# A change to a kernel

A Trainium2 kernel in Tile for eight cores. Each change is traced through the code before it is run; then its result is given, and at the end why.

## The reference

~~~python
import numpy as np
import jax
import jax.numpy as jnp
def _softmax(x, axis=-1):
    return jax.nn.softmax(x, axis=axis)
def _gelu(x):
    return jax.nn.gelu(x, approximate=True)
def _silu(x):
    return jax.nn.silu(x)
def _sigmoid(x):
    return jax.nn.sigmoid(x)
def _layernorm(x, axis=-1, eps=1e-05):
    m = jnp.mean(x, axis=axis, keepdims=True)
    v = jnp.var(x, axis=axis, keepdims=True)
    return (x - m) / jnp.sqrt(v + eps)
def _scatter_add(tgt, idx, src, axis=0):
    return tgt.at[idx].add(src)
def _segment_sum(src, seg, n):
    return jax.ops.segment_sum(src, seg, n)
kernel_name = 'mk_xattn_ffn_d1_seqx_r2_4f4bd9'
def setup_float32(seed: int=0):
    np.random.seed(seed)
    _w = jnp.asarray
    def _rec_inputs():
        import jax
        import jax.numpy as jnp
        _rk = jax.random.key(0)
        x = -0.000125 + 0.9999 * jax.random.normal(jax.random.fold_in(_rk, 1), (8, 512, 2048), jnp.float32)
        _lenS = 512 - jax.random.randint(jax.random.fold_in(_rk, 7), (8,), 0, max(1, 512 // 4) + 1, jnp.int32)
        _lenS2 = 512 - jax.random.randint(jax.random.fold_in(_rk, 8), (8,), 0, max(1, 512 // 4) + 1, jnp.int32)
        _ctx_4096P = jax.random.normal(jax.random.fold_in(_rk, 11), (8, 16, 2048), jnp.float32)
        _ctx_4096c = jax.random.dirichlet(jax.random.fold_in(_rk, 511), 0.3 * jnp.ones((16,), jnp.float32), (8, 512))
        _ctx_4096t = jnp.einsum('bsk,bkd->bsd', _ctx_4096c, _ctx_4096P)
        _ctx_4096t = _ctx_4096t * jax.lax.rsqrt(jnp.mean(jnp.square(_ctx_4096t)) + 1e-12) * 0.953939
        ctx_4096 = -1.52775e-05 + 0.999936 * (_ctx_4096t + 0.3 * jax.random.normal(jax.random.fold_in(_rk, 611), (8, 512, 2048), jnp.float32))
        return (x, ctx_4096)
    x, ctx_4096 = _rec_inputs()
    def _L0_xattn_setup():
        import jax, jax.numpy as jnp
        import numpy as np
        H = 8
        C = 2
        def _autocorrelation(Q, K, V):
            B, L, D = Q.shape
            d = D // H
            q = Q.reshape(B, L, H, d).transpose(0, 2, 1, 3)
            k = K.reshape(B, L, H, d).transpose(0, 2, 1, 3)
            v = V.reshape(B, L, H, d).transpose(0, 2, 1, 3)
            qf = jnp.fft.fft(q, axis=2)
            kf = jnp.fft.fft(k, axis=2)
            corr = jnp.fft.ifft(qf * jnp.conj(kf), axis=2).real
            topk = int(C * np.log(L))
            w, idx = jax.lax.top_k(corr.transpose(0, 1, 3, 2), topk)
            w = jax.nn.softmax(w, axis=-1)
            pos = jnp.arange(L)[:, None]
            out = jnp.zeros_like(v)
            for i in range(topk):
                g = jnp.minimum(idx[:, :, None, :, i] + pos, L - 1)
                out = out + w[:, :, None, :, i] * jnp.take_along_axis(v, g, axis=2)
            return out.transpose(0, 2, 1, 3).reshape(B, L, D)
        key = jax.random.key(0)
        k1, k2, k3 = jax.random.split(key, 3)
        B, L, D = (16, 256, 2048)
        Q = jax.random.normal(k1, (B, L, D), dtype=jnp.float32)
        K = jax.random.normal(k2, (B, L, D), dtype=jnp.float32)
        V = jax.random.normal(k3, (B, L, D), dtype=jnp.float32)
        return {'Q': Q, 'K': K, 'V': V}
    _L0_xattn_all = _L0_xattn_setup()
    _L0_xattn_in = {k: v for k, v in _L0_xattn_all.items() if k in ()}
    del _L0_xattn_all
    def _L0_ffn_setup():
        import jax, jax.numpy as jnp
        import numpy as np
        IN_F = 2048
        OUT_F = 2048
        RANK = 8
        NUM_EXPERTS = 64
        TOP_K = 16
        ROUTER_DIM = 16
        ALPHA = 32
        SCALING = ALPHA / TOP_K
        BOTTLENECK = NUM_EXPERTS * RANK
        key = jax.random.key(0)
        ks = jax.random.split(key, 5)
        x = jax.random.normal(ks[0], (4, 2048, IN_F), dtype=jnp.float32)
        bound_a = float(np.sqrt(6.0 / IN_F))
        A_w = jax.random.uniform(ks[1], (BOTTLENECK, IN_F), jnp.float32, -bound_a, bound_a)
        B_w = jax.random.normal(ks[2], (OUT_F, BOTTLENECK), dtype=jnp.float32) * 0.02
        Wq_w = jax.random.normal(ks[3], (ROUTER_DIM, IN_F), dtype=jnp.float32) * 0.02
        keys = jax.random.normal(ks[4], (NUM_EXPERTS, ROUTER_DIM), dtype=jnp.float32) * 0.01
        return {'x': x, 'A_w': A_w, 'B_w': B_w, 'Wq_w': Wq_w, 'keys': keys}
    _L0_ffn_all = _L0_ffn_setup()
    _L0_ffn_in = {k: v for k, v in _L0_ffn_all.items() if k in ('A_w', 'B_w', 'Wq_w', 'keys')}
    del _L0_ffn_all
    return {'x': x, 'ctx_4096': ctx_4096, 'L0_ffn_A_w': _L0_ffn_in['A_w'], 'L0_ffn_B_w': _L0_ffn_in['B_w'], 'L0_ffn_Wq_w': _L0_ffn_in['Wq_w'], 'L0_ffn_keys': _L0_ffn_in['keys']}
def reference_float32(x, ctx_4096, L0_ffn_A_w, L0_ffn_B_w, L0_ffn_Wq_w, L0_ffn_keys):
    import jax
    import jax.numpy as jnp
    def _L0_xattn_ref(Q, K, V):
        import jax, jax.numpy as jnp
        import numpy as np
        H = 8
        C = 2
        def _autocorrelation(Q, K, V):
            B, L, D = Q.shape
            d = D // H
            q = Q.reshape(B, L, H, d).transpose(0, 2, 1, 3)
            k = K.reshape(B, L, H, d).transpose(0, 2, 1, 3)
            v = V.reshape(B, L, H, d).transpose(0, 2, 1, 3)
            qf = jnp.fft.fft(q, axis=2)
            kf = jnp.fft.fft(k, axis=2)
            corr = jnp.fft.ifft(qf * jnp.conj(kf), axis=2).real
            topk = int(C * np.log(L))
            w, idx = jax.lax.top_k(corr.transpose(0, 1, 3, 2), topk)
            w = jax.nn.softmax(w, axis=-1)
            pos = jnp.arange(L)[:, None]
            out = jnp.zeros_like(v)
            for i in range(topk):
                g = jnp.minimum(idx[:, :, None, :, i] + pos, L - 1)
                out = out + w[:, :, None, :, i] * jnp.take_along_axis(v, g, axis=2)
            return out.transpose(0, 2, 1, 3).reshape(B, L, D)
        return _autocorrelation(Q, K, V)
    def _L0_ffn_ref(x, A_w, B_w, Wq_w, keys):
        import jax, jax.numpy as jnp
        import numpy as np
        IN_F = 2048
        OUT_F = 2048
        RANK = 8
        NUM_EXPERTS = 64
        TOP_K = 16
        ROUTER_DIM = 16
        ALPHA = 32
        SCALING = ALPHA / TOP_K
        BOTTLENECK = NUM_EXPERTS * RANK
        q = jnp.einsum('bsd,rd->bsr', x, Wq_w)
        scores = jnp.einsum('bsr,er->bse', q, keys)
        top_vals, top_idx = jax.lax.top_k(scores, TOP_K)
        top_w = jax.nn.softmax(top_vals, axis=-1)
        gate = jnp.sum(jax.nn.one_hot(top_idx, NUM_EXPERTS, dtype=top_w.dtype) * top_w[..., None], axis=-2)
        z = jnp.einsum('bsd,nd->bsn', x, A_w)
        z = z.reshape(*z.shape[:-1], NUM_EXPERTS, RANK)
        z_gated = (z * gate[..., None]).reshape(*z.shape[:-2], BOTTLENECK)
        out = jnp.einsum('bsn,on->bso', z_gated, B_w) * SCALING
        return out
    x = x + _L0_xattn_ref(_layernorm(x, axis=-1), ctx_4096, ctx_4096)
    x = x + _L0_ffn_ref(_layernorm(x, axis=-1), L0_ffn_A_w, L0_ffn_B_w, L0_ffn_Wq_w, L0_ffn_keys)
    return x
_drawn_inputs = setup_float32
def setup_float32(seed=0):
    import zlib
    import numpy as np
    out = dict(_drawn_inputs(seed))
    spreads = {}
    factors = {}
    for name, (base, spread) in spreads.items():
        noise = np.random.default_rng([zlib.crc32(name.encode()), seed]).standard_normal(out[name].shape)
        drawn = base * np.exp(spread * noise) if base else spread * noise
        out[name] = jnp.asarray(drawn.astype(out[name].dtype))
    for name, factor in factors.items():
        out[name] = (out[name] * factor).astype(out[name].dtype)
    return out
def setup_inputs():
    return {k: jnp.asarray(v).astype(jnp.bfloat16) for k, v in setup_float32(0).items()}
def reference(**inputs):
    out = reference_float32(**{k: v.astype(jnp.float32) for k, v in inputs.items()})
    return jax.tree.map(lambda v: v.astype(jnp.bfloat16), out)
~~~

## The kernel

This version passes the check below.

~~~python
import contextlib
import ml_dtypes
import numpy as np
import concourse.bass as bass
import concourse.tile as tile
from concourse import mybir
from concourse.replica_groups import get_dma_mask_from_physical
from concourse.libnrt import PhysicalAddress, logical_to_physical_core_id
F32 = mybir.dt.float32
I32 = mybir.dt.int32
F16 = mybir.dt.float16
BF16 = mybir.dt.bfloat16
ACT = mybir.ActivationFunctionType
ALU = mybir.AluOpType
AX = mybir.AxisListType
N = 512
D = 2048
CH = ((0, 256), (512, 512), (1024, 512), (1536, 512), (256, 256))
NCH = len(CH)
RSC = 64.0
def input_shard_spec():
    return {
        "x": (("core_a", "core_b", "hbm"), None, None),
        "ctx_4096": (("core_a", "core_b", "hbm"), None, None),
    }
def _mats():
    j = np.arange(256)
    f = np.arange(256)
    th0 = 2 * np.pi * f / N
    fs = f.astype(np.float64)
    fs[0] = 256
    ths = 2 * np.pi * fs / N
    th1 = 2 * np.pi * (f + 0.5) / N
    fwd = np.stack(
        [
            np.cos(np.outer(j + 0.5, th0)),
            np.sin(np.outer(j + 0.5, ths)),
            np.cos(np.outer(j + 0.5, th1)),
            np.sin(np.outer(j + 0.5, th1)),
        ]
    )
    cn = -2 * fwd[2].sum(0)
    c0 = np.zeros(256)
    c0[0] = 512
    tau = np.concatenate([np.arange(255, -1, -1), np.arange(256, N)]) - 1.0
    ir = 2 * np.cos(np.outer(th0, tau))
    ir[0] = 1
    ii = -2 * np.sin(np.outer(ths, tau))
    ii[0] = -np.cos(np.pi * tau)
    ic = np.concatenate([ir, ii]) * 1024 / N
    u = 256.0 - np.arange(256)
    w = 32 / (2 * N)
    a1 = 2 * np.cos(np.outer(th0, u))
    a1[0] = 1
    a2 = -2 * np.sin(np.outer(th1, u))
    b1 = -2 * np.sin(np.outer(ths, u))
    b1[0] = 0
    b2 = 2 * np.cos(np.outer(th1, u))
    b1[:, 0] = 0
    b2[:, 0] = 0
    ny = np.cos(np.pi * u)
    fwd = fwd.reshape(4, 2, 128, 256).transpose(2, 0, 1, 3)
    ic = ic.reshape(4, 128, N).transpose(1, 0, 2)
    inv = np.stack([np.concatenate([a1, a2]), np.concatenate([b1, b2])]) * w
    inv = inv.reshape(2, 4, 128, 256).transpose(2, 0, 1, 3)
    rows = np.concatenate([c0, cn, ny * w])[None]
    eye = np.eye(128)
    sq = np.stack([eye, -eye], axis=1)
    sqb = np.stack([eye, eye[::-1]], axis=1)
    h = np.float16
    return (
        np.ascontiguousarray(fwd).astype(h),
        np.ascontiguousarray(ic).astype(h),
        np.ascontiguousarray(inv).astype(h),
        rows.astype(h),
        np.ascontiguousarray(sq).astype(h),
        np.ascontiguousarray(sqb).astype(ml_dtypes.bfloat16),
    )
def kernel(tc, ins, outs):
    nc = tc.nc
    x, ctx = ins["x"], ins["ctx_4096"]
    Aw, Bw, Wq, keys = (ins["L0_ffn_" + k] for k in ("A_w", "B_w", "Wq_w", "keys"))
    out = outs[0]
    V, S, T, G, Y_ = nc.vector, nc.scalar, nc.tensor, nc.gpsimd, nc.sync
    pid = Y_.partition_id()
    h_fwd, h_ic, h_inv, h_rows, h_sq, h_sqb = [nc.inline_tensor(m, name=f"cmat{i}") for i, m in enumerate(_mats())]
    with tc.sbuf_pool(name="cst", bufs=1) as cst:
        rows = cst.tile([1, 768], F16, name="rows")
        sq = cst.tile([128, 2, 128], F16, name="sq")
        sqb = cst.tile([128, 2, 128], BF16, name="sqb")
        x1 = cst.tile([128, 4, D], BF16, name="x1")
        RT = cst.tile([128, 16, 65], F16, name="RT")
        keysn = cst.tile([64, 16], BF16, name="keysn")
        keysT = cst.tile([16, 64], F16, name="keysT")
        st1 = cst.tile([128, 4, 4, 6], F32, name="st1")
        xT = cst.tile([128, 4, 16, 129], BF16, name="xT")
        avg = cst.tile([128, 128], F16, name="avg")
        am = cst.tile([128, 64], F16, name="am")
        mv1 = cst.tile([128, 4, 2], F32, name="mv1")
        mh = cst.tile([128, 4], F32, name="mh")
        rs1 = cst.tile([128, 4], F32, name="rs1")
        nb1 = cst.tile([128, 4], F32, name="nb1")
        Ib, Jb = sqb[:, 0], sqb[:, 1]
        phf = tc.sbuf_pool(name="phf", bufs=1, side="right")
        pf = phf.__enter__()
        ph1 = tc.sbuf_pool(name="ph1", bufs=1)
        p1 = ph1.__enter__()
        fwd = p1.tile([128, 4, 2, 256], F16, name="fwd")
        ic = p1.tile([128, 4, N], F16, name="ic")
        inv = p1.tile([128, 2, 4, 256], F16, name="inv")
        v511 = p1.tile([1, D], BF16, name="v511")
        cxt = []
        ci = cst.tile([128, 8], I32, name="ci")
        ci2 = cst.tile([128, 16], I32, name="ci2")
        xi = cst.tile([128, 2], I32, name="xi")
        G.iota(xi[:], pattern=[[-128, 2]], base=255, channel_multiplier=-1)
        G.iota(ci2[:], pattern=[[-1024, 2], [1, 8]], base=2032, channel_multiplier=-8)
        G.iota(ci[:], pattern=[[-512, 2], [1, 4]], base=1016, channel_multiplier=-4)
        def gather(dst, src, idx):
            G.indirect_dma_start(out=dst, out_offset=None, in_=src, in_offset=bass.IndirectOffsetOnAxis(ap=idx, axis=0))
        def load_ctx(c):
            c0, w = CH[c]
            t = pf.tile([128, 4, w], BF16, name="cx", bufs=2)
            src = ctx[0].rearrange("t (c w) -> (t c) w", w=w)
            idx, per = (ci, 4) if w == 512 else (ci2, 8)
            for a in range(2):
                n = 128 - a
                j = a * per + c0 // w
                gather(t[0:n, a], src, idx[0:n, j : j + 1])
            Y_.dma_start(out=t[127:128, 1], in_=ctx[0, 511:512, c0 : c0 + w])
            Y_.dma_start(out=t[:, 2:4], in_=ctx[0, 255:511, c0 : c0 + w].rearrange("(a p) c -> p a c", p=128))
            return t
        xmq = pf.tile([128, 2, D], BF16, name="xmq")
        Y_.dma_start(out=xmq[:, 0], in_=x[0, 256:384, :])
        Y_.dma_start(out=xmq[:, 1], in_=x[0, 384:512, :])
        gather(x1[:, 0], x[0], xi[:, 0:1])
        cxt.append(load_ctx(0))
        gather(x1[:, 1], x[0], xi[:, 1:2])
        Y_.dma_start(out=rows[:], in_=h_rows[:, :])
        Y_.dma_start(out=v511[:], in_=ctx[0, 511:512, :])
        Y_.dma_start(out=keysn[:], in_=keys[:, :])
        Y_.dma_start(out=sq[:], in_=h_sq[:, :, :])
        for o in range(2):
            Y_.dma_start(out=fwd[:, 2 * o : 2 * o + 2], in_=h_fwd[:, 2 * o : 2 * o + 2])
        cxt.append(load_ctx(1))
        Y_.dma_start(out=ic[:], in_=h_ic[:, :, :])
        Y_.dma_start(out=inv[:], in_=h_inv[:, :, :, :])
        Y_.dma_start(out=x1[0:1, 2], in_=x[0, 511:512, :])
        Y_.dma_start(out=x1[1:128, 2], in_=x[0, 256:383, :])
        Y_.dma_start(out=x1[:, 3], in_=x[0, 383:511, :])
        Y_.dma_start(out=sqb[:], in_=h_sqb[:, :, :])
        wqn = xT[0:16, 3]
        Y_.dma_start(out=wqn[:, :, 0:128], in_=Wq[:, :].rearrange("r (a b) -> r a b", b=128))
        G.memset(mh[:], -0.5)
        G.memset(avg[:], 1.0 / 64)
        G.memset(xT[:, 0, :, 128:129], 1.0)
        G.memset(RT[:, :, 64:65], 1.0)
        pp = tc.psum_pool(name="pp", bufs=1, reuse_waits="tile")
        ps = pp.__enter__()
        def dft(dst, tag, ring, part, src, cs, scale, corr=None):
            m = 2 * ring + part
            def step(f):
                p = ps.tile([128, cs.stop - cs.start], F32, name=tag, bufs=2)
                fs = slice(f * 128, (f + 1) * 128)
                last = corr is None or (ring == 0 and f == 1)
                for k in range(2):
                    T.matmul(p[:], fwd[:, m, k, fs], src[:, k], start=(k == 0), stop=(k == 1 and last))
                if not last:
                    T.matmul(p[:], rows[0:1, 256 * ring + f * 128 : 256 * ring + (f + 1) * 128], v511[0:1, cs], start=False, stop=True)
                S.activation(dst[:, f], p[:], ACT.Copy, scale=scale)
            return [lambda: step(0), lambda: step(1)]
        def half(eng, tag, dst, a, b, c, d, add):
            t = (pf if tag == "ptmp" else p1).tile([128, 2, dst.shape[-1]], F16, name=tag, bufs=2)
            eng.tensor_mul(dst, a, b)
            eng.tensor_mul(t[:], c, d)
            (eng.tensor_add if add else eng.tensor_sub)(dst, dst, t[:])
        def xq(s):
            return x1[:, s] if s < 2 else xmq[:, s - 2]
        kk, Ps, cko = {}, {}, {}
        def keo(c):
            w, t = CH[c][1], cxt[c]
            ke = pf.tile([128, 2, w], F16, name="ke", bufs=2)
            ko = pf.tile([128, 2, w], F16, name="ko", bufs=2)
            E = V if c == 1 else G
            E.tensor_add(ke[:], t[:, 2:4], t[:, 0:2])
            E.tensor_sub(ko[:], t[:, 2:4], t[:, 0:2])
            cko[c] = ke, ko
        def kdft(c):
            c0, w = CH[c]
            cs = slice(c0, c0 + w)
            ke, ko = cko[c]
            kh = p1.tile([128, 9, w], F16, name="kh", bufs=3)
            Cp, Ck, Sk, Cn, Sn = kh[:, 0:3:2], kh[:, 1:3], kh[:, 3:5], kh[:, 5:7], kh[:, 7:9]
            kk[c] = Ck, Sk, Cp, Cn, Sn
            def fix():
                G.tensor_copy(kh[:, 0], kh[:, 1])
                G.tensor_copy(kh[0:1, 0], kh[0:1, 3])
                G.memset(kh[0:1, 3], 0.0)
            cc = dft(Ck, "mf", 0, 0, ke, cs, 1 / 32, corr=True)
            ss = dft(Sk, "mf", 0, 1, ko, cs, 1 / 32)
            s0 = ss[0]
            ss[0] = lambda: (s0(), fix())
            return cc + ss + dft(Cn, "mf", 1, 0, ke, cs, 1 / 32, corr=True) + dft(Sn, "mf", 1, 1, ko, cs, 1 / 32)
        def qpre(c):
            c0, w = CH[c]
            cs = slice(c0, c0 + w)
            qn = pf.tile([128, 4, w], F16, name="qn", bufs=1)
            for s in range(4):
                if c > 1 and s > 1:
                    S.activation(qn[:, s], xq(s)[:, cs], ACT.Identity, bias=nb1[:, s : s + 1], scale=rs1[:, s : s + 1])
                else:
                    V.tensor_scalar(qn[:, s], xq(s)[:, cs], rs1[:, s : s + 1], nb1[:, s : s + 1], ALU.mult, ALU.add)
            qe = pf.tile([128, 2, w], F16, name="qe", bufs=2)
            qo = pf.tile([128, 2, w], F16, name="qo", bufs=2)
            V.tensor_add(qe[:], qn[:, 2:4], qn[:, 0:2])
            ei = (V if c < 2 else G).tensor_sub(qo[:], qn[:, 2:4], qn[:, 0:2])
            qh = pf.tile([128, 2, 2, w], F16, name="qh", bufs=2)
            cko[c] = qe, qo, qh
            return ei
        def qdft(c):
            c0, w = CH[c]
            cs = slice(c0, c0 + w)
            qe, qo, qh = cko[c]
            return dft(qh[:, 0], "mf", 0, 0, qe, cs, 1 / 32) + dft(qh[:, 1], "mf", 0, 1, qo, cs, 1 / 32)
        def qprod(c):
            Ck, Sk, Cp, Cn, Sn = kk[c]
            qh = cko[c][2]
            P = p1.tile([128, 2, 2, CH[c][1]], F16, name="P", bufs=2)
            Ps[c] = P
            return [
                lambda: half(V, "ptmp", P[:, 0], qh[:, 0], Ck, qh[:, 1], Sk, True),
                lambda: half(V, "ptmp", P[:, 1], qh[:, 0], Sk, qh[:, 1], Cp, False),
            ]
        wts, tst = {}, {}
        def corr(c, i):
            cp = ps.tile([128, N], F32, name="cp", bufs=3)
            tst[c, i] = cp
            for k in range(4):
                T.matmul(cp[:], Ps[c][:, k // 2, k % 2, i * 128 : i * 128 + 128], ic[:, k], start=(k == 0), stop=(k == 3))
        def top(c, i):
            cp = tst[c, i]
            m16 = p1.tile([128, 16], F32, name="m16", bufs=3)
            scr = p1.tile([128, N], F32, name="scr", bufs=2)
            nb = p1.tile([128, 2], F32, name="sm", bufs=3)
            ew = p1.tile([128, N], F16, name="ew", bufs=3)
            V.max(m16[:, 0:8], cp[:])
            V.tensor_scalar(nb[:, 0:1], m16[:, 0:1], -1.0, None, ALU.mult)
            V.match_replace(scr[:], m16[:, 0:8], cp[:], -3.0e38)
            S.activation(ew[:], cp[:], ACT.Exp, bias=nb[:, 0:1])
            V.max(m16[:, 8:16], scr[:])
            tst[c, i] = cp, ew, m16, nb[:, 1:2]
        def maskw(c, i):
            cp, ew, m16, lz = tst[c, i]
            sg = p1.tile([128, N], F16, name="sg", bufs=3)
            dg = p1.tile([128, 2, 128], F16, name="dg", bufs=3)
            V.scalar_tensor_tensor(sg[:], cp[:], m16[:, 11:12], ew[:], ALU.is_ge, ALU.mult, accum_out=lz)
            V.reciprocal(lz, lz)
            S.activation(dg[:], sq[:], ACT.Copy, scale=lz)
            tst[c, i] = sg, dg
        def flip(c, i):
            sg, dg = tst[c, i]
            if i == 0:
                wts[c] = p1.tile([128, 4, CH[c][1]], F16, name="wt", bufs=2)
            wp = ps.tile([128, 4, 128], F32, name="wp", bufs=1)
            for o in range(2):
                for a in range(2):
                    M = sg[:, 256 + a * 128 : 384 + a * 128]
                    F = sg[:, a * 128 : a * 128 + 128]
                    T.matmul(wp[:, 2 * o + a], M, dg[:, 0], start=True, stop=False)
                    T.matmul(wp[:, 2 * o + a], F, dg[:, o], start=False, stop=True)
            S.activation(wts[c][:, :, i * 128 : i * 128 + 128], wp[:], ACT.Copy)
        bk = {}
        def wdft(c):
            c0, w = CH[c]
            cs = slice(c0, c0 + w)
            wt = wts[c]
            wh = p1.tile([128, 4, 2, w], F16, name="wh", bufs=2)
            bk[c] = wh
            r = []
            t2 = "mf" if c == NCH - 1 else "mb"
            for ring in (1, 0):
                r += dft(wh[:, 2 * ring], "mb", ring, 0, wt[:, 0:2], cs, 1.0)
                r += dft(wh[:, 2 * ring + 1], t2, ring, 1, wt[:, 2:4], cs, 1.0)
            return r
        def yprod(c):
            w = CH[c][1]
            Ck, Sk, Cp, Cn, Sn = kk[c]
            wh = bk[c]
            Y = p1.tile([128, 4, 2, w], F16, name="Y", bufs=2)
            bk[c] = Y
            zt = p1.tile([128, 2, w], F16, name="gtmp", bufs=2)
            return [
                lambda: G.tensor_mul(Y[:, 1], Cn, wh[:, 3]),
                lambda: half(V, "ytmp", Y[:, 3], Cn, wh[:, 2], Sn, wh[:, 3], True),
                lambda: G.tensor_mul(zt[:], Sn, wh[:, 2]),
                lambda: half(V, "ytmp", Y[:, 2], Cp, wh[:, 1], Sk, wh[:, 0], False),
                lambda: G.tensor_sub(Y[:, 1], Y[:, 1], zt[:]),
                lambda: half(V, "ytmp", Y[:, 0], Ck, wh[:, 0], Sk, wh[:, 1], True),
            ]
        def inverse(c):
            c0, w = CH[c]
            Y = bk[c]
            tab = p1.tile([128, 2, 2, w], F16, name="tab", bufs=2)
            bk[c] = tab
            def step(ab, i):
                isl = slice(i * 128, (i + 1) * 128)
                pa = ps.tile([128, w], F32, name="mb", bufs=2)
                if ab == 0:
                    T.matmul(pa[:], rows[0:1, 512 + i * 128 : 640 + i * 128], Y[0:1, 2, 0], start=True, stop=False)
                for k in range(4):
                    T.matmul(pa[:], inv[:, ab, k, isl], Y[:, 2 * ab + k // 2, k % 2], start=(k == 0 and ab == 1), stop=(k == 3))
                S.activation(tab[:, ab, i], pa[:], ACT.Copy)
            return [lambda ab=ab, i=i: step(ab, i) for ab in (1, 0) for i in range(2)]
        def finish(c):
            c0, w = CH[c]
            cs = slice(c0, c0 + w)
            tab = bk[c]
            ts = p1.tile([128, 2, w], F16, name="ts", bufs=1)
            if c == NCH - 1:
                with tc.high_priority():
                    V.tensor_add(ts[:, 0], tab[:, 0, 0], tab[:, 1, 0])
                    V.tensor_add(x1[:, 0, cs], x1[:, 0, cs], ts[:, 0])
                    turn(c, ((0,),))
                V.tensor_add(ts[:, 1], tab[:, 0, 1], tab[:, 1, 1])
            else:
                V.tensor_add(ts[:], tab[:, 0], tab[:, 1])
            V.tensor_sub(tab[:, 0], tab[:, 0], tab[:, 1])
            (V if c >= NCH - 2 else G).tensor_copy(tab[0:1, 0, 0], v511[0:1, cs])
            a = 1 if c == NCH - 1 else 0
            V.tensor_add(x1[:, a:2, cs], x1[:, a:2, cs], ts[:, a:2])
            rest = lambda: (G if c <= NCH - 2 else V).tensor_add(x1[:, 2:4, cs], x1[:, 2:4, cs], tab[:, 0])
            if c != NCH - 2:
                rest()
            return rest
        def turn(c, groups=((0, 1), (2, 3)), pool=None, tag="mf"):
            c0, w = CH[c]
            nk = w // 128
            for rr in groups:
                nr = len(rr)
                tp = (pool or ps).tile([128, nr, nk, 128], BF16, name=tag, bufs=2)
                for i, r in enumerate(rr):
                    for k in range(nk):
                        ch = c0 + k * 128
                        T.transpose(tp[:, i, k], x1[:, r, ch : ch + 128], Jb if r < 2 else Ib)
                S.copy(xT[:, rr[0] : rr[0] + nr, c0 // 128 : c0 // 128 + nk, 0:128], tp[:])
        late = [CH[-1][0] // 128 + i for i in range(CH[-1][1] // 128)]
        KO = [k for k in range(16) if k not in late] + late
        hd = {}
        def scores(r, ks):
            sp = hd[r][0]
            for k in ks:
                xk = xT[:, r, k, 0:128]
                if r != 2:
                    T.matmul(sp[:, 128:256], xk, xk, start=(k == KO[0]), stop=False)
                T.matmul(sp[:, 0:65], xk, RT[:, k], start=(r == 2 and k == KO[0]), stop=(k == KO[-1]))
        def zt(r, n):
            zp = hd[r][1]
            if r == 2:
                return hd[r][1 + n // 2][:, n % 2]
            return zp[:, n] if r > 0 or n < 3 else hd[r][2]
        def zs(r, ks, ns=range(4)):
            nt = 128 if r > 0 else 129
            whole = ks == KO or r == 2
            for n in ns:
                for k in ks:
                    T.matmul(
                        zt(r, n),
                        AT[:, k, n * 128 : (n + 1) * 128],
                        xT[:, r, k, 0:nt],
                        start=((whole or n in (0, 3)) and k == KO[0]),
                        stop=((whole or n >= 2) and k == KO[-1]),
                    )
        def centre():
            p = ps.tile([128, 64], F32, name="mf", bufs=2)
            for k in range(16):
                T.matmul(p[:], avg[:], RT[:, k, 0:64], start=(k == 0), stop=(k == 15))
            S.activation(am[:], p[:], ACT.Copy, scale=64.0 / D)
            G.tensor_sub(RT[:, :, 0:64], RT[:, :, 0:64], am[:].unsqueeze(1).to_broadcast([128, 16, 64]))
        with tc.high_priority():
            sq1 = cst.tile([128, 4], F32, name="sq1")
            def sums(src, mean, square):
                n = src.shape[-1]
                for f, scale, acc in ((ACT.Copy, 1.0 / n, mean), (ACT.Square, n**-0.5, square)):
                    jk = pf.tile([128, 4, 512], F16, name="qn", bufs=1)
                    jk = jk[:].rearrange("p a b -> p (a b)")[:, 0:n]
                    S.activation(jk, src, f, scale=scale, accum_out=acc)
            sums(xq(3), mv1[:, 3, 0:1], sq1[:, 3:4])
            sums(xq(1)[:, 1536:2048], sq1[:, 0:1], sq1[:, 1:2])
            G.memset(st1[:, 1, 3, 0:4:3], 256.0)
            for s, n in ((2, 4), (0, 4), (1, 3)):
                for g in range(n):
                    V.bn_stats(st1[:, s, g], xq(s)[:, g * 512 : (g + 1) * 512])
                if s == 1:
                    V.tensor_copy(st1[:, 1, 3, 1:6:3], sq1[:, 0:1].to_broadcast([128, 2]))
                    V.scalar_tensor_tensor(sq1[:, 1:2], sq1[:, 0:1], sq1[:, 0:1], sq1[:, 1:2], ALU.mult, ALU.subtract)
                    V.tensor_scalar(st1[:, 1, 3, 2:6:3], sq1[:, 1:2].to_broadcast([128, 2]), -256.0, None, ALU.mult)
                V.bn_aggr(mv1[:, s], st1[:, s])
            V.scalar_tensor_tensor(sq1[:, 2:3], mv1[:, 3, 0:1], mv1[:, 3, 0:1], sq1[:, 3:4], ALU.mult, ALU.subtract)
            V.tensor_scalar(mv1[:, 3, 1:2], sq1[:, 2:3], -1.0, None, ALU.mult)
            V.tensor_scalar(rs1[:], mv1[:, :, 1], 1e-5, None, ALU.add)
            powi = G.tensor_tensor(rs1[:], rs1[:], mh[:], op=ALU.pow)
            nbi = V.scalar_tensor_tensor(nb1[:], mv1[:, :, 0], -1.0, rs1[:], ALU.mult, ALU.mult)
        def run(steps):
            for f in steps:
                f()
        def span(steps, i, n):
            return steps[len(steps) * i // n : len(steps) * (i + 1) // n]
        def router_weights():
            kp = ps.tile([16, 64], BF16, name="mb", bufs=2)
            T.transpose(kp[:], keysn[:], Ib[0:64, 0:64])
            V.tensor_copy(keysT[:], kp[:])
            for g in range(2):
                rp = ps.tile([128, 8, 64], F32, name="mb", bufs=2)
                for k in range(8):
                    T.matmul(rp[:, k], wqn[:, g * 8 + k, 0:128], keysT[:], start=True, stop=True)
                S.activation(RT[:, g * 8 : g * 8 + 8, 0:64], rp[:], ACT.Copy, scale=RSC)
        def load_weights():
            phf.__exit__(None, None, None)
            phw = tc.sbuf_pool(name="phw", bufs=1, side="right", reuse_waits="tile")
            pw = phw.__enter__()
            AT = pw.tile([128, 16, N], BF16, name="AT")
            BT = pw.tile([128, 4, D], BF16, name="BT")
            Y_.dma_start_transpose(out=AT[:], in_=Aw[:, :])
            Y_.dma_start_transpose(out=BT[:], in_=Bw[:, :])
            return phw, AT, BT
        if True:
            keo(0)
            with tc.issue_after(powi.ins):
                run(kdft(0))
            qi = qpre(0)
            run(qdft(0))
            run(qprod(0))
            warm = ps.tile([128, 2, 128], F32, name="wp", bufs=1)
            for _ in range(70):
                T.matmul(warm[:], avg[:], avg[:].unsqueeze(1).to_broadcast([128, 2, 128]), start=True, stop=True)
            with tc.issue_after(qi.ins):
                keo(1)
            for c in range(NCH - 1):
                nt = CH[c][1] // 128
                nxt, prv = c + 1 < NCH, c > 0
                if c == 0:
                    corr(c, 0)
                ks = kdft(c + 1) if nxt else []
                ws = wdft(c - 1) if prv else []
                ys, qs, iv, qp = [], [], [], []
                for i in range(nt):
                    if i + 1 < nt:
                        corr(c, i + 1)
                    top(c, i)
                    if i == 0:
                        run(ws)
                        run(ks[:2])
                    if i == nt // 2 - 1:
                        run(ks[2:])
                        if prv:
                            ys = yprod(c - 1)
                            run(ys[:2])
                        if nxt:
                            qi = qpre(c + 1)
                            qs = qdft(c + 1)
                    if i == nt // 2:
                        run(qs)
                        run(ys[2:4])
                    if i > 0:
                        flip(c, i - 1)
                    if i == nt - 1:
                        run(ys[4:])
                        if nxt:
                            qp = qprod(c + 1)
                            run(qp[:1])
                        if prv:
                            iv = inverse(c - 1)
                            run(iv[:2])
                    maskw(c, i)
                run(qp[1:])
                run(iv[2:])
                flip(c, nt - 1)
                if nxt:
                    corr(c + 1, 0)
                if prv:
                    finish(c - 1)
                    turn(c - 1)
                if c == 0:
                    router_weights()
                if c + 2 < NCH:
                    with tc.issue_after((qi if c > 0 else powi).ins):
                        cxt.append(load_ctx(c + 2))
                        keo(c + 2)
                if c + 2 == NCH:
                    phw, AT, BT = load_weights()
            c = NCH - 1
            corr(c, 1)
            top(c, 0)
            ws = wdft(c - 1)
            run(ws[:4])
            top(c, 1)
            run(ws[4:])
            maskw(c, 0)
            maskw(c, 1)
            flip(c, 0)
            flip(c, 1)
            ys = yprod(c - 1)
            run(ys)
            iv = inverse(c - 1)
            ws = wdft(c)
            run(ws[:1] + iv[:1] + ws[1:4] + iv[1:2] + ws[4:])
            run(iv[2:])
            run(yprod(c))
            centre()
            rest = finish(c - 1)
            turn(c - 1, ((0,),))
            run(inverse(c))
            hd[0] = (
                ps.tile([128, 256], F32, name="cp", bufs=3),
                ps.tile([128, 3, 129], F32, name="cp", bufs=3),
                ps.tile([128, 129], F32, name="cp", bufs=3),
            )
            scores(0, KO[:14])
            zs(0, KO[:10])
            rest()
            finish(c)
            scores(0, KO[14:])
            hd[2] = [ps.tile([128, 256], F32, name="mb", bufs=2), ps.tile([128, 2, 128], F32, name="mb", bufs=2)]
        ph1.__exit__(None, None, None)
        with tc.sbuf_pool(name="ph2", bufs=1, reuse_waits="tile") as p2:
            quarters = [(0, 512), (512, 1024), (1024, 1536), (1536, 2048)]
            order = (0, 2, 1, 3)
            pieces = {r: quarters for r in order}
            pieces[0] = [(0, 256), (256, 512)] + quarters[1:]
            land = {(r, lo): p2.tile([128, 7, hi - lo], BF16, name=f"land{r}_{lo}") for r in order for lo, hi in pieces[r]}
            lands = [t[:] for t in land.values()]
            os = [p2.tile([128, D], BF16, name=f"o{r}") for r in range(4)]
            mv2 = p2.tile([128, 4, 5], F32, name="mv2")
            asum = p2.tile([128, 4], F32, name="asum")
            gates_of = {}
            queue, held = [], []
            def gates(r):
                sp = hd[r][0]
                sc = p2.tile([128, 3, 64], F32, name="scs", bufs=2)
                m8 = p2.tile([128, 20], F32, name="m8", bufs=2)
                jk = p2.tile([128, 128], F32, name="jk", bufs=1)
                sqs, nm, rr, r2, mu = (mv2[:, r, i : i + 1] for i in range(5))
                if r != 2:
                    V.tensor_tensor_reduce(jk[:], sp[:, 128:256], Ib, RSC * RSC / D, RSC * RSC * 1e-5, ALU.mult, ALU.add, sqs)
                else:
                    V.reduce_sum(sqs, pr[:], axis=AX.X)
                    V.tensor_scalar(sqs, sqs, RSC * RSC * 1e-5, None, ALU.add)
                V.tensor_scalar(nm, sp[:, 64:65], -RSC * RSC / D / D, None, ALU.mult)
                V.scalar_tensor_tensor(rr, sp[:, 64:65], nm, sqs, ALU.mult, ALU.add)
                G.tensor_tensor(rr, rr, mh[:, 0:1], op=ALU.pow)
                V.tensor_scalar(mu, sp[:, 64:65], -64.0 / D, None, ALU.mult)
                dmu = p2.tile([128, 128], F16, name="dmu", bufs=1)
                V.tensor_scalar(dmu[:], sq[:, 0], mu, None, ALU.mult)
                mp = ps.tile([128, 512], F32, name="wp", bufs=1)[:, 0:128]
                T.matmul(mp, avg[:], dmu[:], start=True, stop=True)
                V.max(m8[:, 0:8], sp[:, 0:64])
                V.tensor_scalar(sc[:, 0], sp[:, 0:64], m8[:, 0:1], None, ALU.subtract)
                V.match_replace(sc[:, 1], m8[:, 0:8], sp[:, 0:64], -3.0e38)
                m2i = V.max(m8[:, 8:16], sc[:, 1])
                ex = S.activation(sc[:, 2], sc[:, 0], ACT.Exp, scale=rr)
                mub = p2.tile([128, 128], F32, name="mub", bufs=2)
                with tc.issue_after(ex.ins):
                    S.copy(mub[:], mp)
                with tc.issue_after(m2i.ins):
                    V.tensor_scalar(r2, rr, 2.0 * RSC, None, ALU.mult)
                V.scalar_tensor_tensor(sc[:, 1], sp[:, 0:64], m8[:, 15:16], sc[:, 2], ALU.is_ge, ALU.mult, accum_out=m8[:, 17:18])
                V.reciprocal(m8[:, 18:19], m8[:, 17:18])
                ge = p2.tile([128, 64, 8], BF16, name="ge", bufs=2)
                gi = V.tensor_scalar(ge[:], sc[:, 1].unsqueeze(2).to_broadcast([128, 64, 8]), m8[:, 18:19], r2, ALU.mult, ALU.mult)
                gp = ps.tile([128, 512], F32, name="wp", bufs=1)[:].rearrange("p (n t) -> p n t", n=4)
                gef = ge[:].rearrange("p e r -> p (e r)")
                for n in range(4):
                    T.matmul(gp[:, n], gef[:, n * 128 : (n + 1) * 128], Ib, start=True, stop=True)
                gates_of[r] = mub, gp, gi.ins
            def ffn(r, between):
                mub, gp, gi = gates_of[r]
                zf = p2.tile([128, 4, 128], F32, name="zf", bufs=1)
                zg = p2.tile([128, 4, 128], BF16, name="zg", bufs=2)
                cut = 2 if r > 0 else 4
                for m in range(0, 4, cut):
                    for n in range(m, m + cut):
                        z = zt(r, n)
                        a = z[:, 128:129] if r == 0 else asum[:, n : n + 1]
                        with tc.issue_after(gi) if n > 0 else contextlib.nullcontext():
                            V.scalar_tensor_tensor(zf[:, n], mub[:], a, z[:, 0:128], ALU.mult, ALU.add)
                    for n in range(m, m + cut, 2):
                        zi = V.tensor_mul(zg[:, n : n + 2], zf[:, n : n + 2], gp[:, n : n + 2])
                if r == 0:
                    with tc.issue_after(zi.ins):
                        V.tensor_copy(asum[:, 0:3], hd[0][1][:, :, 128])
                        V.tensor_copy(asum[:, 3:4], hd[0][2][:, 128:129])
                o = os[r]
                for q in range(4):
                    cuts = [c for c in pieces[r] if c[0] // 512 == q]
                    for lo, hi in cuts:
                        early = q == 1 or (r == 0 and lo == 0)
                        po = ps.tile([128, hi - lo], F32, name="cp" if early else "mf", bufs=3 if early else 2)[:]
                        with tc.issue_after(pi.ins) if (r == 0 and 0 < lo <= 1024) or (r == 2 and lo == 512) else contextlib.nullcontext():
                            for n in range(4):
                                pi = T.matmul(po, zg[:, n], BT[:, n, lo:hi], start=(n == 0), stop=(n == 3 and r >= 2))
                        if r < 2:
                            pi = T.matmul(po, Jb, x1[:, r, lo:hi], start=False, stop=True)
                            S.copy(o[:, lo:hi], po)
                        else:
                            V.tensor_add(o[:, lo:hi], po, x1[:, r, lo:hi])
                        send(o[:, lo:hi], land[r, lo])
                        queue.append((o[:, lo:hi].unsqueeze(1), slice(0, 1), r, slice(lo, hi)))
                        held.append((land[r, lo][:], slice(1, 8), r, slice(lo, hi)))
                        if r > 0 or q >= 1:
                            n = 1 if r > 0 or q == 1 else 4
                            if r == 0 and q == 1:
                                queue[:0] = held[:1]
                            else:
                                queue.extend(held[:n])
                            del held[:n]
                        for st in queue:
                            store(*st)
                        queue.clear()
                    if q == 0 and r == 0:
                        q0i = pi
                        with tc.issue_after(pi.ins):
                            scores(2, KO[10:])
                    if q == 1:
                        between()
                    if q == 2 and r == 0:
                        hd[2].append(ps.tile([128, 2, 128], F32, name="cp", bufs=3))
                    if q == 2 and r == 0:
                        with tc.issue_after(q0i.ins):
                            zs(2, KO[14:], (0,))
                            zs(2, KO, (1,))
                    if q == 3 and r == 0:
                        zs(2, KO, (2, 3))
                for st in held:
                    store(*st)
                held.clear()
            def store(src, ranks, r, cols):
                if r < 2:
                    parts = [(0, 128, 128 - 128 * r)]
                elif r == 3:
                    parts = [(0, 128, 383)]
                else:
                    parts = [(0, 1, 511), (1, 112, 256), (113, 15, 368)]
                for p0, n, t0 in parts:
                    Y_.dma_start(
                        out=out[ranks, t0 : t0 + n, cols].rearrange("b t c -> t b c"),
                        in_=src[p0 : p0 + n],
                        cond=(pid == 0),
                    )
            sent = [0]
            def send(src, dst):
                sem = cc.sems[sent[0]]
                for arm in tc.SwitchCoreId([mybir.EngineType.Pool], n=256):
                    rank = arm.logical % 8
                    l0 = arm.logical - rank
                    pas = [
                        PhysicalAddress.from_phys(logical_to_physical_core_id(l0 + k, arm.node_id_4), node_id=arm.node_id_4)
                        for k in range(8)
                    ]
                    pa = pas[0]
                    masks = [get_dma_mask_from_physical(p.phys, pa.phys) for p in pas]
                    if rank == 0:
                        if sent[0] == 0:
                            cc.wait_entry_barrier(synchronizes=lands)
                        cc.wait_inc(sem, sum(m.bit_count() for m in masks[1:]), acquire=[dst[:]])
                    else:
                        cc.remote_dma(
                            dst[:, rank - 1],
                            src,
                            remote_sem=sem,
                            pid=pa.pnc,
                            routing_id=pa.rid,
                            local_sem=cc.sems[len(lands)],
                            dma_engine_mask=masks[rank],
                        )
                        if sent[0] == len(lands) - 1:
                            cc.wait_inc(cc.sems[len(lands)], masks[rank].bit_count() * len(lands), acquire_for_writing=[t[:] for t in os])
                sent[0] += 1
            with tc.collective(replica_groups=[list(range(8))], shared_outs=lands, sems=len(lands) + 1) as cc:
                gates(0)
                zs(0, KO[10:])
                j2 = os[3][:, 0:512]
                pr = cst.tile([128, 4], F32, name="pr")
                for i in range(4):
                    S.activation(j2, x1[:, 2, i * 512 : (i + 1) * 512], ACT.Square, scale=RSC / D**0.5, accum_out=pr[:, i : i + 1])
                turn(NCH - 2, ((2, 3), (1,)))
                turn(NCH - 1, ((2,), (1,), (3,)))
                scores(2, KO[:10])
                zs(2, KO[:14], (0,))
                for r, nx in zip(order, order[1:] + (None,)):
                    if nx is None:
                        ffn(r, lambda: None)
                        break
                    if nx != 2:
                        tag, n = ("cp", 3) if nx == 1 else ("mb", 2)
                        hd[nx] = (ps.tile([128, 256], F32, name=tag, bufs=n), ps.tile([128, 4, 128], F32, name=tag, bufs=n))
                    def between():
                        if nx != 2:
                            scores(nx, KO)
                        gates(nx)
                    ffn(r, between)
                    if r > 0:
                        zs(nx, KO)
        pp.__exit__(None, None, None)
        phw.__exit__(None, None, None)
~~~

## The check

Each version is built for the chip and then run in the instruction-level simulator with its race detector on. The run must end, and the outputs must be finite and agree with the reference within bounds. A version can fail by a data race, a semaphore race, a deadlock, NaN or inf, wrong values, a read of memory that it has not written, or a refusal by the build. The simulator fills memory that was never written with NaN and refuses most reads of bytes that still belong to an earlier tile. Tile gives a tile its slot at its first write; tiles of one tag take their slots in the order in which the code first writes them, while other ready work may be reordered; a deadlock over slots is found when the kernel is built.

## Change 1, to the kernel above

~~~diff
--- before.py
+++ after.py
@@ -595,14 +595,24 @@
                     for lo, hi in cuts:
                         early = q == 1 or (r == 0 and lo == 0)
                         po = ps.tile([128, hi - lo], F32, name="cp" if early else "mf", bufs=3 if early else 2)[:]
-                        with tc.issue_after(pi.ins) if (r == 0 and 0 < lo <= 1024) or (r == 2 and lo == 512) else contextlib.nullcontext():
-                            for n in range(4):
-                                pi = T.matmul(po, zg[:, n], BT[:, n, lo:hi], start=(n == 0), stop=(n == 3 and r >= 2))
-                        if r < 2:
-                            pi = T.matmul(po, Jb, x1[:, r, lo:hi], start=False, stop=True)
-                            S.copy(o[:, lo:hi], po)
+                        if r == 0 and q == 3:
+                            for h in (lo, lo + 256):
+                                ph = po[:, h - lo : h - lo + 256]
+                                for n in range(4):
+                                    T.matmul(ph, zg[:, n], BT[:, n, h : h + 256], start=(n == 0), stop=False)
+                                T.matmul(ph, Jb, x1[:, r, h : h + 256], start=False, stop=True)
+                                S.copy(o[:, h : h + 256], ph)
+                                if h == lo:
+                                    zs(2, KO, range(2, 4))
                         else:
-                            V.tensor_add(o[:, lo:hi], po, x1[:, r, lo:hi])
+                            with tc.issue_after(pi.ins) if (r == 0 and 0 < lo <= 1024) or (r == 2 and lo == 512) else contextlib.nullcontext():
+                                for n in range(4):
+                                    pi = T.matmul(po, zg[:, n], BT[:, n, lo:hi], start=(n == 0), stop=(n == 3 and r >= 2))
+                            if r < 2:
+                                pi = T.matmul(po, Jb, x1[:, r, lo:hi], start=False, stop=True)
+                                S.copy(o[:, lo:hi], po)
+                            else:
+                                V.tensor_add(o[:, lo:hi], po, x1[:, r, lo:hi])
                         send(o[:, lo:hi], land[r, lo])
                         queue.append((o[:, lo:hi].unsqueeze(1), slice(0, 1), r, slice(lo, hi)))
                         held.append((land[r, lo][:], slice(1, 8), r, slice(lo, hi)))
@@ -628,8 +638,6 @@
                         with tc.issue_after(q0i.ins):
                             zs(2, KO[14:], (0,))
                             zs(2, KO, (1,))
-                    if q == 3 and r == 0:
-                        zs(2, KO, (2, 3))
                 for st in held:
                     store(*st)
                 held.clear()
~~~

### Trace

1. The diff, in order.
   - Hunk 1a: for r == 0, q == 3 the single five-matmul chain into `po` becomes two 256-column chains over `ph`, each with its own `S.copy` into `o`. This touches tag "mf" (one tile, one bank), `zg`, `BT`, `x1[:, 0]` and `os[0]`.
   - Hunk 1b: after the first half's copy, `zs(2, KO, range(2, 4))` is issued. This touches `hd[2][2]` (tag "cp"), `AT` and `xT[:, 2]`.
   - Hunk 1c: every other piece takes the old code in the `else`, with `pi` assigned only there.
   - Hunk 2: the old `zs(2, KO, (2, 3))` at the end of q == 3 is removed.

2. Loop values. `pieces[0]` is (0,256), (256,512), (512,1024), (1024,1536), (1536,2048). The filter `c[0] // 512 == q` with q = 3 gives only (1536,2048), so the new branch runs once, with lo = 1536. `early` is False there, so `po` is [128, 512] F32 of "mf", 2048 bytes, which is exactly one bank. The loop gives h = 1536 and 1792, and `ph` is `po[:, 0:256]` then `po[:, 256:512]`. `BT[:, n, 1536:1792]` and `1792:2048` lie inside D = 2048, and `x1` likewise. The two `S.copy` targets, `o[:, 1536:1792]` and `o[:, 1792:2048]`, together cover what `send(o[:, lo:hi], ...)` and the stores read. No bytes of the piece are left unwritten.

3. Operands. `zg[:, n]` is [128,128] BF16 stationary and `BT[...]` [128,256] BF16 moving, with the output F32 in PSUM, 256 columns from byte 0 or byte 1024 of the bank. `Jb` with `x1` is BF16 as before. The copy is ScalarE reading PSUM and writing SBUF, which is allowed. Slicing `po`, already an AP, by columns is plain indexing.

4. Do the two chains spoil each other through the written bits? The Trainium skill's PSUM page says that a starting matmul clears the bits of the whole 2 KiB bank on the quadrants it writes, without touching data.
   - Half 1: n = 0 starts, n = 1..3 add, and the `Jb` matmul (start=False, stop=True) adds and ends the chain.
   - Half 2: its n = 0 `start` clears the bits of columns 0..255 as well, but nothing accumulates there any more. Columns 256..511 are overwritten at n = 0, then added to four times.

   The hazard would be half 2's start falling inside half 1's chain. Half 1 writes the bank, `S.copy(o[:, h : h + 256], ph)` reads it, and half 2 writes the bank again. Tile keeps dependencies per bank between two engines, so the copy follows all of half 1 and half 2 follows the copy. The start cannot move into the open chain.

5. Is there a PSUM collision between ScalarE reading columns 0..255 and TensorE writing columns 256..511? Same bank and same quadrants would raise the error even with disjoint columns. The same-bank tracking within one tensor puts a wait on half 2's first matmul for the first copy. What fills that wait is `zs`, whose output is a different bank. `ph` is a view of `po`'s tile, so the tracker sees a single tensor.

6. Does `hd[2][2]` exist when `zs(2, KO, range(2, 4))` runs? `hd[2]` starts with two "mb" tiles. The third comes from `if q == 2 and r == 0: hd[2].append(...)`, which executes at the end of trip q = 2. At q = 3, `zt(2, 2)` gives `hd[2][1 + 1][:, 0]` and `zt(2, 3)` gives `hd[2][2][:, 1]`. Inside `zs`, `whole` is True, so n = 2 starts at KO[0] and stops at KO[15], then n = 3 does the same. The chains run one after the other in one bank. The calls are the same matmuls as the removed ones, and (2, 3) equals range(2, 4). They run once because `if h == lo` holds only for h = 1536. Nothing is doubled or lost.

7. Inputs of `zs`: `xT[:, 2, k, 0:128]` for all k needs the turns of row 2. The last chunks come from `turn(NCH - 2, ((2, 3), (1,)))` and `turn(NCH - 1, ((2,), ...))`, both issued before any `ffn`. `AT` was loaded earlier and already feeds `zs(0, ...)`.

8. Can slot order form a cycle? First writes of "cp" from this phase: `hd[0][0]`, `hd[0][1]`, `hd[0][2]`, then `po` at lo = 0, `po` at lo = 512, then `hd[2][2]`, then `ffn(2)`'s `po` at lo = 512 and `hd[1]`'s pair. The moved call leaves that sequence intact. The sixth tile needs the third of the freed slots. They are freed by the readers of `hd[0][0]` in `gates(0)`, by the `asum` copies and the zf reads for `hd[0][1]` and `hd[0][2]`, and by `S.copy` of the `po` tiles. None of these depends on the q = 3 chain or its second half. Conversely, half 2 needs only the first copy, `zg`, `BT`, `Jb` and `x1`. So TensorE holding `zs` between the halves waits only on things already issued.

   For "mf", the pieces at 256, 1024 and 1536 rotate through two slots. The 1536 tile is freed by its second copy, before `ffn(2)` needs it.

9. `pi` is no longer set in q = 3 of r = 0. Its uses are the `issue_after` for r = 0 with 0 < lo <= 1024, the one for r = 2 at lo = 512 (set by r = 2's lo = 0 piece in the same call), and, at q == 0 of r = 0, `q0i = pi` and the `issue_after` around `scores(2, KO[10:])`. None of these reads a q = 3 value. The old condition was false at lo = 1536, so no ordering edge was dropped either.

10. Other names: `ph` and `h` are new locals of `ffn`. The tables' `h` belongs to `_mats`, and the pools are `phf`, `ph1` and `phw`. The reuse of `n` is harmless, since `n = 1 if ... else 4` is assigned after the matmuls and before its use.

11. Semaphores and remote traffic: `send`, `cc.sems[...]` and the counts stay at one send per piece. The remote DMA's source now has two writers, both traced before it and both overlapping `o[:, lo:hi]`, so it depends on both. `sent` advances as before, against `len(lands)`.

12. Consumer of the moved `zs`: `ffn(2)` reads `zt(2, 2)` and `zt(2, 3)` later in program order, after both stops. `hd[2][2]` is not read in between.

13. Weighing. Results are arithmetically the same sums, over disjoint columns. The riskiest new access is half 2's starting matmul in the bank that ScalarE is reading. `S.copy(o[:, h : h + 256], ph)`, traced between the halves on the same `po` tile, closes it through the bank dependency. No fault was found on slots, names, bits or semaphores. The forecast is a pass.

Verdict before the run: it passes the check (chance of passing: 94 in 100).

### Result

The version passed the check.

## Why change 1 passed

A near version gave wrong values:

~~~text
AssertionError: relative error 4.289508e-01 > 2e-2
assert 0.42895075396326393 < 0.02
~~~

From that version to this one:

~~~diff
--- before.py
+++ after.py
@@ -594,15 +594,24 @@
                     cuts = [c for c in pieces[r] if c[0] // 512 == q]
                     for lo, hi in cuts:
-                        by_add = r >= 2 or (r == 0 and q >= 2)
                         early = q == 1 or (r == 0 and lo == 0)
                         po = ps.tile([128, hi - lo], F32, name="cp" if early else "mf", bufs=3 if early else 2)[:]
-                        with tc.issue_after(pi.ins) if (r == 0 and 0 < lo <= 1024) or (r == 2 and lo == 512) else contextlib.nullcontext():
-                            for n in range(4):
-                                pi = T.matmul(po, zg[:, n], BT[:, n, lo:hi], start=(n == 0), stop=(n == 3 and by_add))
-                        if not by_add:
-                            pi = T.matmul(po, Jb, x1[:, r, lo:hi], start=False, stop=True)
-                            S.copy(o[:, lo:hi], po)
+                        if r == 0 and q == 3:
+                            for h in (lo, lo + 256):
+                                ph = po[:, h - lo : h - lo + 256]
+                                for n in range(4):
+                                    T.matmul(ph, zg[:, n], BT[:, n, h : h + 256], start=(n == 0), stop=False)
+                                T.matmul(ph, Jb, x1[:, r, h : h + 256], start=False, stop=True)
+                                S.copy(o[:, h : h + 256], ph)
+                                if h == lo:
+                                    zs(2, KO, range(2, 4))
                         else:
-                            V.tensor_add(o[:, lo:hi], po, x1[:, r, lo:hi])
+                            with tc.issue_after(pi.ins) if (r == 0 and 0 < lo <= 1024) or (r == 2 and lo == 512) else contextlib.nullcontext():
+                                for n in range(4):
+                                    pi = T.matmul(po, zg[:, n], BT[:, n, lo:hi], start=(n == 0), stop=(n == 3 and r >= 2))
+                            if r < 2:
+                                pi = T.matmul(po, Jb, x1[:, r, lo:hi], start=False, stop=True)
+                                S.copy(o[:, lo:hi], po)
+                            else:
+                                V.tensor_add(o[:, lo:hi], po, x1[:, r, lo:hi])
                         send(o[:, lo:hi], land[r, lo])
                         queue.append((o[:, lo:hi].unsqueeze(1), slice(0, 1), r, slice(lo, hi)))
@@ -630,6 +639,4 @@
                             zs(2, KO[14:], (0,))
                             zs(2, KO, (1,))
-                    if q == 3 and r == 0:
-                        zs(2, KO, (2, 3))
                 for st in held:
                     store(*st)
~~~

What the near version broke in the piece that is split here is the residual of row group 0 in the last quarter. `G.iota(xi[:], pattern=[[-128, 2]], base=255, channel_multiplier=-1)` indexes the gather into `x1[:, 0]`, so partition p holds token 255 - p. `turn` transposes it with `Jb` (`eye[::-1]`), so the FFN sum in `po` has token 128 + p at partition p, the order that `store` assumes (`t0` = 128 for r = 0). The residual must therefore be reversed over partitions before it is added.

Each half keeps that with `T.matmul(ph, Jb, x1[:, r, h : h + 256], start=False, stop=True)`, over the same 256 columns as its `BT` slice.

The near version had `by_add = r >= 2 or (r == 0 and q >= 2)`, so columns 1024 to 2047 of row group 0 took `V.tensor_add(o[:, lo:hi], po, x1[:, r, lo:hi])`. That adds token 255 - p to the FFN of token 128 + p: every value is finite, and 128 of 512 rows in half of the columns are wrong, an eighth of the output. The message names no tensor region, but a relative error of 0.43 fits this and no other differing line changes values.

The split itself is safe because half 1 is complete before half 2's start clears the bank's bits, as the PSUM page describes. The rule on row order comes from the code.

On a chip. No chip run of this version is shown, and a pass in the simulator leaves that open.

The trace in hindsight. The forecast was right. Step 4 decided it: half 1's chain ends before half 2's start, and its five matmuls per half, `Jb` included, recount correctly. Step 2's column cover, step 6's single `zs` call and step 8's "cp" order also hold.

The trace treats the `Jb` matmul as one more addend and never asks why it is there. Partition p of `x1[:, 0]` is token 255 - p, which makes that matmul the line the values depend on. Step 13's riskiest access is therefore the bank, while the near failure was in the row order.

The result settles the doubt over the same-bank read in the simulator only, and the one over the slot order when the kernel is built.

To carry over. When a residual add is split or moved between a permuting matmul and an elementwise add, check from the gather indices and the store offsets which token each partition holds on both sides, for every row group.
